# A change to a kernel

A Trainium2 kernel in raw Bass. Each change is traced through the code before it is run; then its result is given, and at the end why.

## The inputs

The reference program's inputs, by name, type and shape:

~~~text
x: float32 [3125, 256]
src: int32 [50000]
dst: int32 [50000]
L0_gnn_W: float32 [256, 256]
L0_gnn_att_src: float32 [8, 32]
L0_gnn_att_dst: float32 [8, 32]
L0_gnn_bias: float32 [256]
L0_gnn_gamma: float32 [256]
L0_gnn_beta: float32 [256]
L0_ffn_router_w: float32 [8, 256]
L0_ffn_w1: float32 [8, 682, 256]
L0_ffn_w2: float32 [8, 256, 682]
L0_ffn_w3: float32 [8, 682, 256]
L1_gnn_W: float32 [256, 256]
L1_gnn_b: float32 [256]
L1_ffn_W_fx: float32 [256, 512]
L1_ffn_b_fx: float32 [512]
L1_ffn_W_x: float32 [256, 512]
L1_ffn_b_x: float32 [512]
L1_ffn_W_slice: float32 [64, 64]
L1_ffn_b_slice: float32 [64]
L1_ffn_W_q: float32 [64, 64]
L1_ffn_W_k: float32 [64, 64]
L1_ffn_W_v: float32 [64, 64]
L1_ffn_W_out: float32 [512, 256]
L1_ffn_b_out: float32 [256]
L1_ffn_temperature: float32 [1, 8, 1, 1]
~~~

## The kernel

This version passes the check below. Parts that the changes do not touch are left out, as marked.

~~~python
from contextlib import ExitStack
import numpy as np
import concourse.bass as bass
from concourse import mybir
F32 = mybir.dt.float32
I32 = mybir.dt.int32
U32 = mybir.dt.uint32
ALU = mybir.AluOpType
ACT = mybir.ActivationFunctionType
AX = mybir.AxisListType.X
N, C, E = 3125, 256, 50000
P, NT = 125, 25
TB = 5
H, D = 8, 32
EP = 128
ET = 392
SB = 14
NB = ET // SB
Q, J = 98, 4
XW = C + H
RW = C + 2 * H
NO_ROW = ET * EP
NO_CHAIN = ET
BIG = 3e38
EPS = 1e-5
class Steps:
    def __init__(self, sem):
        self.sem, self.n, self.turn = sem, 0, None
# ... lines 29 to 32 left out
    def loop(self, turn, k):
        self.turn, self.k, self.first = turn, k, self.n
    def end(self, turns):
        assert self.n - self.first == self.k, (self.n - self.first, self.k)
        self.n, self.turn = self.first + self.k * turns, None
class Kernel:
# ... lines 39 to 41 left out
        self.steps = {e: Steps(self.sem(f"{e}_steps")) for e in ("pe", "act", "dve", "pool")}
    def sb(self, name, shape, dt=F32, ctx=None):
        return (ctx or self.ctx).enter_context(self.nc.sbuf_tensor(name, shape, dt))
    def sem(self, name):
        s = self.nc.semaphore(name)
        if self.opened is None:
            return self.ctx.enter_context(s)
        self.opened.append(self.layer.enter_context(s))
        return self.opened[-1]
    def gather_sem(self, name):
        return self.ctx.enter_context(self.nc.semaphore(name))
# ... lines 53 to 66 left out
    k.ps = [k.ctx.enter_context(k.nc.psum_tensor(f"bank{i}", [128, 512], F32)) for i in range(8)]
    k.ident = k.sb("ident", [128, 128])
    k.ones = k.sb("ones", [128, 128])
    k.res = k.sb("res", [P, NT, C])
# ... lines 71 to 73 left out
    k.node = k.sb("node", [P, NT])
    k.deg = k.sb("deg", [P, NT])
    k.main_row = k.sb("main_row", [P, NT], I32)
    k.chain_row = k.sb("chain_row", [P, NT], I32)
# ... lines 78 to 95 left out
    k.parts = k.dram("parts", [ET * EP + 1, RW])
    k.chains = k.dram("chains", [ET + 1, RW])
def index_phase(k):
    nc, st = k.nc, k.steps
    ctx = ExitStack()
    with ctx:
        sb = lambda n, s, d=F32: k.sb(n, s, d, ctx)
# ... lines 103 to 108 left out
        before = sb("before", [P, NT])
# ... lines 110 to 112 left out
        start, end, last = sb("start", [P, NT]), sb("end", [P, NT]), sb("last", [P, NT])
# ... lines 114 to 148 left out
        def _(pool):
# ... lines 150 to 161 left out
            for t in range(NT):
                pool.indirect_dma_start(out=window[:, t, :], out_offset=None, in_=k.dst_pad.rearrange("(a b) -> a b", b=EP),
                                        in_offset=bass.IndirectOffsetOnAxis(ap=tile_i[:, t:t + 1], axis=0)).then_inc(windows_in, 16)
# ... lines 165 to 236 left out
def norm_stats(k, dve, src, ready, deviations, roots):
    v, me = k.nc.vector, k.steps["dve"]
# ... lines 239 to 242 left out
    even, odd, mean, var = k.stats[:, :, 1], k.stats[:, :, 4], k.mv[:, :, 0], k.mv[:, :, 1]
# ... lines 244 to 255 left out
def project_phase(k):
    nc, st = k.nc, k.steps
    ctx = ExitStack()
    with ctx:
        sb = lambda n, s, d=F32: k.sb(n, s, d, ctx)
# ... lines 261 to 263 left out
        xn = sb("xn", [P, TB, C])
# ... lines 265 to 335 left out
def spread_phase(k):
    nc, st = k.nc, k.steps
    ctx = ExitStack()
    with ctx:
        sb = lambda n, s, d=F32: k.sb(n, s, d, ctx)
# ... lines 341 to 345 left out
        spread, turned, taken = k.sem("spread"), k.sem("s_turned"), k.sem("s_taken")
# ... lines 347 to 358 left out
        def _(pool):
            for j in range(J):
                pool.indirect_dma_start(out=firsts[:, j, :], out_offset=None, in_=k.adst_tab,
                                        in_offset=bass.IndirectOffsetOnAxis(ap=k.tile_dst[:, j:j + 1], axis=0)).then_inc(firsts_in, 16)
# ... lines 363 to 376 left out
        def _(act):
            for h in range(H):
                act.wait_ge(turned, h + 1)
                nc.scalar.copy(k.adst_e[:, :, h].rearrange("p (q j) -> p j q", j=J), k.ps[h % 4][:, 0:ET].rearrange("p (j q) -> p j q", j=J)).then_inc(taken, 1)
        @block.vector
        def _(dve):
# ... lines 383 to 385 left out
            for h in range(H):
# ... lines 387 to 389 left out
                m.then_inc(spread, 1)
def edge_phase(k, name, table, width, weighted):
    nc, st = k.nc, k.steps
# ... lines 393 to 396 left out
    R = 4
    with ctx:
        sb = lambda n, s, d=F32: k.sb(f"{name}_{n}", s, d, ctx)
        sem = lambda n: k.sem(f"{name}_{n}")
        ix = [sb(f"ix{s}", [EP, SB], I32) for s in range(R)]
# ... lines 402 to 411 left out
        ix_made, issuing = sem("ix_made"), sem("issuing")
        rows_in = [k.gather_sem(f"{name}_rows_in{s}") for s in range(R)]
# ... lines 414 to 417 left out
        weights_made, messages, sums, taken = sem("weights_made"), sem("messages"), sem("sums"), sem("taken")
        block = ctx.enter_context(nc.Block())
        @block.sync
        def _(sp):
# ... lines 422 to 424 left out
            def load(b, s, guarded=True):
                if guarded:
                    sp.wait_ge(same_made, b)
                sp.dma_start(dstb[s][:, :], dst_rows[bass.ds(b, 1), :].to_broadcast([EP, SB * EP])).then_inc(dstb_in[s], 16)
            def store(b, s, turn):
# ... lines 430 to 432 left out
                sp.dma_start(out_rows[:, bass.ds(b, 1), :, :].rearrange("e b t c -> e (b t) c"), outs[s][:, :, :]).then_inc(outs_out[s], 16)
# ... lines 434 to 445 left out
        def _(pool):
            with pool.Fori(0, NB // R) as i:
                for s in range(R):
                    b = i * R + s
                    pool.wait_ge(sums, b * SB + SB)
                    nc.gpsimd.tensor_copy(ix[s][:, :], k.src_e[:, bass.ds(b * SB, SB)]).then_inc(ix_made, 1)
                    pool.wait_ge(ix_made, b + 1)
                    pool.sem_inc(issuing, 1)
                    for t in range(SB):
                        pool.indirect_dma_start(out=rows[s][:, t, :], out_offset=None, in_=table,
                                                in_offset=bass.IndirectOffsetOnAxis(ap=ix[s][:, t:t + 1], axis=0)).then_inc(rows_in[s], 16)
        @block.vector
        def _(dve):
            v, me = nc.vector, st["dve"]
            dve.sem_inc(same_made, 1)
            with dve.Fori(0, NB // R) as i:
                if weighted:
                    me.loop(i, 2 * R)
                for s in range(R):
# ... lines 465 to 475 left out
                    dve.wait_ge(rows_in[s], 16 * SB * i + 16 * SB)
# ... lines 477 to 482 left out
                    v.tensor_tensor(shifted[:, :, :], logit[:, :, :], outs[s % 2][:, :, C + H:RW], ALU.subtract).then_inc(less_max, 1)
                    dve.wait_ge(weights_made, b + 2)
# ... lines 485 to 492 left out
        def _(pe):
            pe.sem_inc(sums, R * SB)
            with pe.Fori(0, NB // R) as i:
                for s in range(R):
                    b = i * R + s
                    if weighted:
                        pe.wait_ge(logits_made, b + 1)
                        pe.wait_ge(weights_made, b + 1)
# ... lines 501 to 507 left out
                    if not weighted:
                        pe.wait_ge(rows_in[s], 16 * SB * i + 16 * SB)
                    for t in range(SB):
                        if weighted and t % (SB // 2) == 0:
# ... lines 512 to 516 left out
        def _(act):
            act.sem_inc(taken, BK)
            act.sem_inc(weights_made, 1)
            with act.Fori(0, NB // R) as i:
                for s in range(R):
                    b = i * R + s
                    act.wait_ge(outs_free, b + 1)
                    if weighted:
                        act.wait_ge(logits_turned, b + 1)
                        nc.scalar.copy(masks[:, :], k.ps[0][0:SB * H, EP:3 * EP]).then_inc(masks_in, 1)
                        act.wait_ge(maxima_turned, b + 1)
                        nc.scalar.copy(outs[s % 2][:, :, C + H:RW], k.ps[0][:, 384:384 + SB * H].rearrange("p (t h) -> p t h", h=H)).then_inc(maxima_in, 1)
                        act.wait_ge(less_max, b + 1)
                        nc.scalar.activation(rows[s][:, :, C:C + H], shifted[:, :, :], ACT.Exp).then_inc(weights_made, 1)
# ... lines 531 to 536 stand in the diff
    w = RW if weighted else C
    with ctx:
        sb = lambda n, s, d=F32: k.sb(f"{name}c_{n}", s, d, ctx)
        sem = lambda n: k.sem(f"{name}c_{n}")
        lasts, carried = sb("lasts", [Q, J, w]), sb("carried", [Q, J, w])
        last_t = [sb(f"last_t{c}", [128, ET]) for c in range(2)]
        sum_t = [sb(f"sum_t{c}", [128, ET]) for c in range(2)]
        dummy = sb("dummy", [1, RW])
        if weighted:
# ... lines 546 to 566 stand in the diff
                me = st["pool"]
                nc.gpsimd.memset(dummy[:, 0:C + H], 0.0)
                me(pool, nc.gpsimd.memset(dummy[:, C + H:RW], -BIG))
                pool.sem_inc(dummies, 1)
                me(pool, nc.gpsimd.memset(sel[:, :], 1.0))
                me(pool, nc.gpsimd.affine_select(out=sel[:, :], in_=sel[:, :], compare_op=ALU.is_ge, fill=0.0, base=0,
# ... lines 573 to 578 stand in the diff
            for c in range(2):
                for j in range(J):
                    m = nc.tensor.transpose(k.ps[c][:, j * Q:(j + 1) * Q], lasts[:, j, c * 128:(c + 1) * 128], k.ident[0:Q, 0:Q])
                m.then_inc(turned, 1)
            if weighted:
                for c in range(2):
                    for j in range(J):
                        m = nc.tensor.transpose(k.ps[2 + c][0:H, j * Q:(j + 1) * Q], lasts[:, j, C + c * H:C + (c + 1) * H], k.ident[0:Q, 0:Q])
# ... lines 587 to 589 left out
                for c in range(2):
                    nc.tensor.matmul(k.ps[4 + c][:, 0:ET], sel[:, c * 128:(c + 1) * 128], keep[:, :], start=True, stop=True)
                    nc.tensor.matmul(k.ps[6 + c][:, 0:ET], sel[:, c * 128:(c + 1) * 128], scale[:, :], start=True, stop=True).then_inc(spread, 1)
            pe.wait_ge(scanned, 3 if weighted else 2)
            for c in range(2):
                for j in range(J):
                    m = nc.tensor.transpose(k.ps[c][0:Q, j * 128:(j + 1) * 128], sum_t[c][:, j:ET:J], k.ident[:, :])
                m.then_inc(back, 1)
            if weighted:
                for c, t in enumerate((den_c, max_c)):
                    for j in range(J):
                        m = nc.tensor.transpose(k.ps[2 + c][0:Q, j * H:(j + 1) * H], t[:, j:ET:J], k.ident[0:H, 0:H])
                    m.then_inc(back, 1)
        @block.scalar
        def _(act):
            if weighted:
                act.wait_ge(drops, 1)
                nc.scalar.activation(keep[:, :], keep[:, :], ACT.Exp).then_inc(factors, 1)
                nc.scalar.activation(scale[:, :], scale[:, :], ACT.Exp).then_inc(factors, 1)
        @block.vector
        def _(dve):
# ... lines 611 to 616 left out
            if weighted:
# ... lines 618 to 623 left out
                me(dve, v.tensor_tensor(keep[:, 1:ET], max_c[:, 0:ET - 1], max_c[:, 1:ET], ALU.subtract))
                me(dve, v.tensor_tensor(keep[:, :], keep[:, :], k.joins[0:H, :], ALU.mult))
                v.tensor_tensor(scale[:, :], max_t[:, :], max_c[:, :], ALU.subtract).then_inc(drops, 1)
# ... lines 627 to 630 left out
                for c in range(2):
                    dve.wait_ge(spread, c + 1)
                    me(dve, v.tensor_tensor(last_t[c][:, :], last_t[c][:, :], k.ps[6 + c][:, 0:ET], ALU.mult))
                    v.tensor_tensor_scan(sum_t[c][:, :], k.ps[4 + c][:, 0:ET], last_t[c][:, :], 0.0, ALU.mult, ALU.add).then_inc(scanned, 1)
# ... lines 635 to 637 left out
            for c in range(2):
                dve.wait_ge(back, c + 1)
                me(dve, v.tensor_copy(carried[:, :, c * 128:(c + 1) * 128], k.ps[c][0:Q, :].rearrange("p (j c) -> p j c", j=J)))
            if weighted:
                for c in range(2):
# ... lines 643 to 757 stand in the diff
        self.xn = k.sb(f"{name}_xn", [P, TB, C], F32, ctx)
        self.xt = k.sb(f"{name}_xt", [128, TB, 2, P], F32, ctx)
        self.made, self.turned, self.kept, self.multiplied, self.taken = (
            k.sem(f"{name}_{n}") for n in ("made", "turned", "kept", "multiplied", "taken"))
    def on_tensor(self, pe, multiply):
        pe.sem_inc(self.turned, TB)
        pe.sem_inc(self.multiplied, TB)
        with pe.Fori(0, NT // TB) as i:
            for s in range(TB):
                pe.wait_ge(self.made, i * TB + s + 1)
                pe.wait_ge(self.kept, i * TB + TB if s < 3 else i * TB + s - 2 + TB)
                for c in range(2):
                    m = self.k.nc.tensor.transpose(self.k.ps[s % 3][:, c * P:(c + 1) * P], self.xn[:, s, c * 128:(c + 1) * 128], self.k.ident[0:P, 0:P])
# ... lines 771 to 774 left out
                multiply(s).then_inc(self.multiplied, 1)
    def on_scalar(self, act):
        act.sem_inc(self.kept, TB)
        with act.Fori(0, NT // TB) as i:
            for s in range(TB):
# ... lines 780 to 786 stand in the diff
            me.loop(i, steps)
# ... lines 788 to 796 stand in the diff
            me.end(NT // TB)
def tile_of(a, t):
    return a[:, bass.ds(t, 1), :].rearrange("p a c -> p (a c)")
def normed(k, out, t):
    return k.nc.vector.tensor_scalar(out, tile_of(k.res, t), k.mv[:, bass.ds(t, 1), 0:1].rearrange("p a c -> p (a c)"),
                                     k.rstd[:, bass.ds(t, 1)], ALU.subtract, ALU.mult)
NE, HID = 8, 682
M = 128
NI = (2 * N + NE * (M - 1)) // M
HH = HID // 2
HB = [(a, b, min(128, HH - 128 * b)) for a in range(2) for b in range(3)]
def router_phase(k):
    nc, st = k.nc, k.steps
    ctx = ExitStack()
    with ctx:
        sb = lambda n, s, d=F32: k.sb(f"r_{n}", s, d, ctx)
        sem = lambda n: k.sem(f"r_{n}")
# ... lines 814 to 820 left out
        peak, idx, den = sb("peak", [P, NT]), sb("idx", [P, NT]), sb("den", [P, NT])
        tiles, tiles_i, ends, begins = sb("tiles", [P, NE]), sb("tiles_i", [P, NE], I32), sb("ends", [P, NE]), sb("begins", [P, NE])
        pos, hi, lo = sb("pos", [P, 2, NT]), sb("hi", [P, 2, NT]), sb("lo", [P, 2, NT])
        hi_i = sb("hi_i", [P, 2, NT], I32)
        before = sb("before", [P, P])
        at_lane, at_item = sb("at_lane", [P, 2 * NT, M]), sb("at_item", [P, 2 * NT, NI])
        over = sb("over", [P, NI, NE])
# ... lines 828 to 833 left out
        def _(sp):
            sp.dma_start(rw[:, :], k.a["L0_ffn_router_w"]).then_inc(rw_in, 16)
            sp.dma_start(k.x1_tab.rearrange("(p t) c -> p t c", p=P), k.res[:, :, :]).then_inc(xn_out, 16)
# ... lines 837 to 849 left out
        def _(pe):
# ... lines 851 to 864 left out
            nc.tensor.matmul(k.ps[1][0:P, 0:NT * NE], k.ones[0:P, 0:P], flat, start=True, stop=True).then_inc(counted, 1)
# ... lines 866 to 870 left out
        def _(act):
# ... lines 872 to 874 left out
            nc.scalar.activation(prob[:, :, :], prob[:, :, :], ACT.Exp).then_inc(exped, 1)
        @block.vector
        def _(dve):
# ... lines 878 to 885 left out
            def fill(t, s):
                me(dve, normed(k, q.xn[:, s, :], t))
                return v.tensor_scalar(tile_of(xn1, t), q.xn[:, s, :], 1.0, None, ALU.mult)
            def take(t, s):
# ... lines 890 to 894 left out
            v.tensor_tensor(prob[:, :, :], prob[:, :, :], wide(peak), ALU.subtract).then_inc(less_peak, 1)
# ... lines 896 to 960 left out
        sb = lambda n, s, d=F32: k.sb(f"w_{n}", s, d, ctx)
        sem = lambda n: k.sem(f"w_{n}")
# ... lines 963 to 1020 left out
def experts_phase(k):
    nc = k.nc
    ctx = ExitStack()
    with ctx:
        sb = lambda n, s, d=F32: k.sb(f"e_{n}", s, d, ctx)
        sem = lambda n: k.sem(f"e_{n}")
        ix = [sb(f"ix{s}", [M, 1], I32) for s in range(2)]
# ... lines 1028 to 1035 left out
        ix_made, issuing, x_turned, x_kept = sem("ix_made"), sem("issuing"), sem("x_turned"), sem("x_kept")
# ... lines 1037 to 1041 left out
        def _(pool):
            with pool.Fori(0, NI // 2) as i:
                for s in range(2):
# ... lines 1045 to 1048 left out
                    pool.indirect_dma_start(out=x[s][:, :], out_offset=None, in_=k.xn_tab,
                                            in_offset=bass.IndirectOffsetOnAxis(ap=ix[s][:, 0:1], axis=0)).then_inc(x_in[s], 16)
# ... lines 1051 to 1061 left out
        def _(pe):
# ... lines 1063 to 1079 left out
            def weights(w, c, e, a):
# ... lines 1081 to 1167 left out
def combine_phase(k):
    nc, st = k.nc, k.steps
    ctx = ExitStack()
    with ctx:
        sb = lambda n, s, d=F32: k.sb(f"c_{n}", s, d, ctx)
        sem = lambda n: k.sem(f"c_{n}")
        ys = sb("ys", [P, TB, 2, C])
        ix = sb("ix", [P, 2, TB], I32)
        x1_in, ix_made, issuing, rows_used = sem("x1_in"), sem("ix_made"), sem("issuing"), sem("rows_used")
        rows_in = k.gather_sem("c_rows_in")
        block = ctx.enter_context(nc.Block())
        @block.sync
        def _(sp):
            sp.dma_start(k.res[:, :, :], k.x1_tab.rearrange("(p t) c -> p t c", p=P)).then_inc(x1_in, 16)
        @block.gpsimd
        def _(pool):
            with pool.Fori(0, NT // TB) as i:
                pool.wait_ge(rows_used, i + 1)
                nc.gpsimd.tensor_copy(ix[:, 0, :], k.place[:, 0, bass.ds(i * TB, TB)])
                nc.gpsimd.tensor_copy(ix[:, 1, :], k.place[:, 1, bass.ds(i * TB, TB)]).then_inc(ix_made, 1)
                pool.wait_ge(ix_made, i + 1)
                pool.sem_inc(issuing, 1)
                for s in range(TB):
                    for j in range(2):
                        pool.indirect_dma_start(out=ys[:, s, j, :], out_offset=None, in_=k.y_tab,
                                                in_offset=bass.IndirectOffsetOnAxis(ap=ix[:, j, s:s + 1], axis=0)).then_inc(rows_in, 16)
        @block.vector
        def _(dve):
            v, me = nc.vector, st["dve"]
            dve.sem_inc(rows_used, 1)
            dve.wait_ge(x1_in, 16)
            with dve.Fori(0, NT // TB) as i:
                me.loop(i, 2)
                dve.wait_ge(rows_in, 32 * TB * i + 32 * TB)
# ... lines 1202 to 1206 left out
                dve.sem_inc(rows_used, 1)
                me.end(NT // TB)
def gnn_table_phase(k):
    nc, st = k.nc, k.steps
    ctx = ExitStack()
    with ctx:
        xn = k.sb("g_xn", [P, NT, C], F32, ctx)
        deviations, roots, made, out_done = (k.sem(f"g_{n}") for n in ("deviations", "roots", "made", "out_done"))
        block = ctx.enter_context(nc.Block())
        @block.sync
        def _(sp):
            sp.wait_ge(made, NT)
            sp.dma_start(k.xn_tab.rearrange("(p t) c -> p t c", p=P), xn[:, :, :]).then_inc(out_done, 16)
# ... lines 1220 to 1224 left out
        def _(dve):
            norm_stats(k, dve, k.res, None, deviations, roots)
            with dve.Fori(0, NT) as t:
                normed(k, tile_of(xn, t), t).then_inc(made, 1)
def gnn_node_phase(k):
    nc, st = k.nc, k.steps
    ctx = ExitStack()
    with ctx:
        sb = lambda n, s, d=F32: k.sb(f"n_{n}", s, d, ctx)
        sem = lambda n: k.sem(f"n_{n}")
        q = Turning(k, "n", ctx)
# ... lines 1236 to 1246 stand in the diff
            sp.dma_start(w[:, :, :], k.a["L1_gnn_W"].rearrange("(a p) c -> p a c", p=128)).then_inc(w_in, 16)
# ... lines 1248 to 1254 stand in the diff
            for c in range(2):
                for a in range(2):
                    m = nc.tensor.transpose(k.ps[c][:, a * 128:(a + 1) * 128], w[:, a, c * 128:(c + 1) * 128], k.ident[:, :])
                m.then_inc(w_turned, 1)
            pe.wait_ge(w_ready, 2)
            def multiply(s):
                for c in range(2):
                    m = nc.tensor.matmul(k.ps[3 + s][0:P, 0:C], q.xt[:, s, c, :], wt[:, c, :], start=(c == 0), stop=(c == 1))
                return m
            q.on_tensor(pe, multiply)
        @block.scalar
        def _(act):
            q.on_scalar(act)
# ... lines 1268 to 1274 stand in the diff
            for c in range(2):
                dve.wait_ge(w_turned, c + 1)
                v.tensor_copy(wt[:, c, :], k.ps[c][:, 0:C]).then_inc(w_ready, 1)
            dve.wait_ge(bias_in, 16)
            with dve.Fori(0, NT) as t:
                me.loop(t, 1)
                me(dve, v.scalar_tensor_tensor(out=tile_of(k.res, t), in0=bias[:, :], scalar=part[:, bass.ds(t, 1)], in1=tile_of(k.res, t), op0=ALU.mult, op1=ALU.add))
# ... lines 1282 to 1292 stand in the diff
def attention_phase(k):
    nc, st = k.nc, k.steps
    ctx = ExitStack()
    with ctx:
        sb = lambda n, s, d=F32: k.sb(f"t_{n}", s, d, ctx)
        sem = lambda n: k.sem(f"t_{n}")
# ... lines 1299 to 1308 left out
        xn = sb("xn", [P, TB, C + 1])
# ... lines 1310 to 1312 left out
        wt = sb("wt", [128, NT, NP, P])
# ... lines 1314 to 1321 left out
        made, turned, kept, logits, biased, peaked, less, exped, summed, weighed, w_turned, w_kept, added = (
            sem(n) for n in ("made", "turned", "kept", "logits", "biased", "peaked", "less", "exped", "summed", "weighed", "w_turned", "w_kept", "added"))
        mid, mid_pe, mid_act = sem("mid"), sem("mid_pe"), sem("mid_act")
        result, joined, stored = sem("result"), sem("joined"), sem("stored")
# ... lines 1326 to 1328 left out
        def _(sp):
# ... lines 1330 to 1334 left out
            sp.dma_start(b_slice[:, :, :], k.a["L1_ffn_b_slice"].rearrange("(a b c) -> a b c", a=1, b=1).to_broadcast([1, H, HD])).then_inc(small_in, 16)
            sp.dma_start(temp[:, :], k.a["L1_ffn_temperature"].rearrange("a h b c -> a (h b c)")).then_inc(small_in, 16)
            sp.dma_start(temp_b[:, :], k.a["L1_ffn_temperature"].rearrange("a h b c -> a (h b c)").to_broadcast([128, H])).then_inc(small_in, 16)
            sp.dma_start(b_out[:, :], k.a["L1_ffn_b_out"].rearrange("(a c) -> a c", a=1).to_broadcast([P, C])).then_inc(bout_in, 16)
# ... lines 1339 to 1343 left out
            with sp.Fori(0, NT // TB) as i:
                sp.wait_ge(joined, i * TB + TB)
                sp.dma_start(rows[:, bass.ds(i * TB, TB), :], k.res[:, bass.ds(i * TB, TB), :]).then_inc(stored, 16)
            sp.wait_ge(stored, 16 * (NT // TB))
        @block.gpsimd
        def _(pool):
# ... lines 1350 to 1356 left out
            g.memset(xn[:, :, C:C + 1], 1.0).then_inc(xones, 1)
            def less_peak(t, s):
                pool.wait_ge(peaked, t + 1)
                g.tensor_tensor(logit[:, s, :, :], logit[:, s, :, :], peak[:, s, :].rearrange("p (h a) -> p h a", a=1).to_broadcast([P, H, HD]), ALU.subtract).then_inc(less, 1)
            def weigh(t, s):
                pool.wait_ge(summed, t + 1)
                g.tensor_tensor(logit[:, s, :, :], logit[:, s, :, :], total[:, s, :].rearrange("p (h a) -> p h a", a=1).to_broadcast([P, H, HD]), ALU.mult).then_inc(weighed, 1)
# ... lines 1364 to 1373 left out
        def _(pe):
# ... lines 1375 to 1391 left out
            t_.matmul(k.ps[7][0:P, :], k.ones[0:1, 0:P], bias_row[:, :], start=True, stop=True).then_inc(prep_pe, 1)
            pe.wait_ge(prep, NP + 4)
            pe.wait_ge(xones, 2)
            def turn(t, s):
                pe.wait_ge(made, t + 1)
# ... lines 1397 to 1468 left out
            for t in range(NT):
                if t >= 8:
                    pe.wait_ge(joined, t - 7)
# ... lines 1472 to 1475 left out
        def _(act):
# ... lines 1477 to 1483 left out
            def exp(t, s):
                act.wait_ge(less, t + 1)
                a_.activation(logit[:, s, :, :], logit[:, s, :, :], ACT.Exp).then_inc(exped, 1)
            def keep_w(t, s):
                act.wait_ge(w_turned, t + 1)
                a_.copy(wt[:, bass.ds(t, 1), :, :].rearrange("p b a n -> p (b a n)"), X[:, 0:NP * P]).then_inc(w_kept, 1)
# ... lines 1490 to 1504 left out
            a_.activation(score[:, :, :], score[:, :, :], ACT.Exp, scale=float(HD) ** -0.5).then_inc(mid_act, 1)
        @block.vector
        def _(dve):
# ... lines 1508 to 1519 left out
            v.tensor_tensor(r, r, temp[:, :].rearrange("p (h a) -> p h a", a=1).to_broadcast([1, H, HD]), ALU.mult).then_inc(prep, 1)
            for c in range(2):
                v.tensor_tensor(w_comb[:, c, :].rearrange("p (h g) -> p h g", h=H), k.ps[4 + c][:, :].rearrange("p (h g) -> p h g", h=H),
                                temp_b[:, :].rearrange("p (h a) -> p h a", a=1).to_broadcast([128, H, HD]), ALU.mult).then_inc(prep, 1)
# ... lines 1524 to 1528 left out
            def fill(t, s):
                normed(k, xn[:, s, 0:C], t).then_inc(made, 1)
# ... lines 1531 to 1535 left out
            def add_up(t, s):
                dve.wait_ge(exped, t + 1)
                me(dve, v.tensor_reduce(total[:, s, :], logit[:, s, :, :], AX, ALU.add))
                v.reciprocal(total[:, s, :], total[:, s, :]).then_inc(summed, 1)
# ... lines 1540 to 1570 left out
            v.tensor_tensor(token[:, :, :], k.ps[3][:, :].rearrange("p (a g) -> p a g", a=NP),
                            diag[:, :].rearrange("p (b g) -> p b g", b=1).to_broadcast([128, NP, 128]), ALU.mult).then_inc(mid, 1)
# ... lines 1573 to 1581 left out
            v.tensor_tensor(score[:, :, :], score[:, :, :], apeak[:, :].rearrange("p (a b) -> p a b", b=1).to_broadcast([128, NP, HD]), ALU.subtract).then_inc(mid_act, 1)
# ... lines 1583 to 1585 left out
            for d in range(2):
                rows = slice(64 * d, 64 * d + 64)
                m = v.tensor_tensor(attn[rows, :, 64 * d:64 * d + 64], score[rows, :, :],
                                    asum[rows, :].rearrange("p (a b) -> p a b", b=1).to_broadcast([64, NP, HD]), ALU.mult)
# ... lines 1590 to 1598 left out
            me(dve, v.tensor_tensor(k.res[:, :, :], k.res[:, :, :], b_out[:, :].rearrange("p (a c) -> p a c", a=1).to_broadcast([P, NT, C]), ALU.add))
            for t in range(NT):
                dve.wait_ge(result, t + 1)
                v.tensor_tensor(k.res[:, t, :], k.res[:, t, :], k.ps[t % 8][0:P, 0:C], ALU.add).then_inc(joined, 1)
def build(nc, out, **arrays):
    ctx = ExitStack()
    with ctx:
# ... lines 1606 to 1608 left out
        with ExitStack() as gat:
            k.adst_e = k.sb("adst_e", [EP, ET, H], F32, gat)
            with ExitStack() as projecting:
                k.xh = k.sb("xh", [P, NT, RW], F32, projecting)
                index_phase(k)
                project_phase(k)
                spread_phase(k)
# ... lines 1616 to 1621 stand in the diff
        k.open_layer()
        router_phase(k)
        with ExitStack() as moe:
            k.w1t, k.w3t = (k.sb(n, [128, 2, NE, HID], F32, moe) for n in ("w1t", "w3t"))
            k.w2t = k.sb("w2t", [128, 6, NE, C], F32, moe)
            weights_phase(k)
            experts_phase(k)
        combine_phase(k)
        k.close_layer()
# ... lines 1631 to 1638 stand in the diff
def kernel(**inputs):
    import numpy as _np
    import concourse.bacc as _bacc
    from concourse import mybir as _mybir
    from concourse.bass_utils import run_bass_kernel_spmd as _run
# ... lines 1644 to 1653 left out
~~~

## The check

Each version is built for the chip and then run in the instruction-level simulator with its race detector on. The run must end, and the outputs must be finite and agree with the reference within bounds. A version can fail by a data race, a semaphore race, a deadlock, NaN or inf, wrong values, a read of memory that it has not written, or a refusal by the build. The simulator fills memory that was never written with NaN and refuses most reads of bytes that still belong to an earlier tile.

## Change 1, to the kernel above

~~~diff
--- before.py
+++ after.py
@@ -531,6 +531,10 @@
                     for t in range(SB):
                         act.wait_ge(sums, b * SB + t + 1 + R * SB)
                         nc.scalar.copy(outs[s % 2][:, t, 0:sums_w], k.ps[1 + t % BK][:, 0:sums_w]).then_inc(taken, 1)
+def gather_rows(pool, into, table, row, rows_in):
+    for t in range(NT):
+        pool.indirect_dma_start(out=into[:, t, :], out_offset=None, in_=table,
+                                in_offset=bass.IndirectOffsetOnAxis(ap=row[:, t:t + 1], axis=0)).then_inc(rows_in, 16)
 def chain_phase(k, name, weighted):
     nc, st = k.nc, k.steps
     ctx = ExitStack()
@@ -546,21 +550,22 @@
             den_t, max_t, den_c, max_c, neg, keep, scale = (sb(n, [H, ET]) for n in ("den_t", "max_t", "den_c", "max_c", "neg", "keep", "scale"))
             sel = sb("sel", [H, C])
         lasts_in, dummies, sel_made, turned = sem("lasts_in"), sem("dummies"), sem("sel_made"), sem("turned")
+        dummies_out = sem("dummies_out")
         drops, factors, spread, scanned, back, rows_made, stored = (sem(n) for n in ("drops", "factors", "spread", "scanned", "back", "rows_made", "stored"))
         block = ctx.enter_context(nc.Block())
         @block.sync
         def _(sp):
-            sp.dma_start(lasts[:, :, :], k.parts[0:ET * EP, :].rearrange("(q j e) c -> q j e c", q=Q, j=J)[:, :, EP - 1, 0:w]).then_inc(lasts_in, 16)
             if weighted:
                 sp.wait_ge(dummies, 1)
-                sp.dma_start(k.parts[NO_ROW:NO_ROW + 1, :], dummy[:, :]).then_inc(stored, 16)
-                sp.dma_start(k.chains[NO_CHAIN:NO_CHAIN + 1, :], dummy[:, :]).then_inc(stored, 16)
+                sp.dma_start(k.parts[NO_ROW:NO_ROW + 1, :], dummy[:, :]).then_inc(dummies_out, 16)
+                sp.dma_start(k.chains[NO_CHAIN:NO_CHAIN + 1, :], dummy[:, :]).then_inc(dummies_out, 16)
+            sp.dma_start(lasts[:, :, :], k.parts[0:ET * EP, :].rearrange("(q j e) c -> q j e c", q=Q, j=J)[:, :, EP - 1, 0:w]).then_inc(lasts_in, 16)
             if weighted:
                 sp.dma_start(k.xh[:, :, 0:XW], k.xh_tab.rearrange("(p t) c -> p t c", p=P)).then_inc(stored, 16)
                 sp.dma_start(k.xh[:, :, XW:RW], k.adst_tab.rearrange("(p t) c -> p t c", p=P)).then_inc(stored, 16)
             sp.wait_ge(rows_made, 1)
             sp.dma_start(k.chains[0:ET, 0:w].rearrange("(q j) c -> q j c", j=J), carried[:, :, :]).then_inc(stored, 16)
-            sp.wait_ge(stored, 80 if weighted else 16)
+            sp.wait_ge(stored, 48 if weighted else 16)
         @block.gpsimd
         def _(pool):
             if weighted:
@@ -573,6 +578,8 @@
                                                  pattern=[[1, C]], channel_multiplier=-D))
                 nc.gpsimd.affine_select(out=sel[:, :], in_=sel[:, :], compare_op=ALU.is_ge, fill=0.0, base=D - 1,
                                         pattern=[[-1, C]], channel_multiplier=D).then_inc(sel_made, 1)
+                pool.wait_ge(dummies_out, 32)
+            gather_rows(pool, k.mains, k.parts[:, :], k.main_row, k.mains_in)
         @block.tensor
         def _(pe):
             pe.wait_ge(lasts_in, 16)
@@ -643,115 +650,110 @@
                     dve.wait_ge(back, c + 3)
                     me(dve, v.tensor_copy(carried[:, :, C + c * H:C + (c + 1) * H], k.ps[2 + c][0:Q, 0:J * H].rearrange("p (j h) -> p j h", j=J)))
             dve.sem_inc(rows_made, 1)
-def gather_nodes(k, pool, width, main, chain, ix, sems):
-    nc = k.nc
-    ix_made, issuing, rows_in, rows_used = sems
-    with pool.Fori(0, NT // TB) as i:
-        pool.wait_ge(rows_used, i + 1)
-        nc.gpsimd.tensor_copy(ix[:, 0, :], k.main_row[:, bass.ds(i * TB, TB)])
-        nc.gpsimd.tensor_copy(ix[:, 1, :], k.chain_row[:, bass.ds(i * TB, TB)]).then_inc(ix_made, 1)
-        pool.wait_ge(ix_made, i + 1)
-        pool.sem_inc(issuing, 1)
-        for s in range(TB):
-            pool.indirect_dma_start(out=main[:, s, :], out_offset=None, in_=k.parts[:, :],
-                                    in_offset=bass.IndirectOffsetOnAxis(ap=ix[:, 0, s:s + 1], axis=0)).then_inc(rows_in, 16)
-            pool.indirect_dma_start(out=chain[:, s, :], out_offset=None, in_=k.chains[:, :],
-                                    in_offset=bass.IndirectOffsetOnAxis(ap=ix[:, 1, s:s + 1], axis=0)).then_inc(rows_in, 16)
 def gat_node_phase(k):
     nc, st = k.nc, k.steps
     ctx = ExitStack()
+    BODIES = NT // TB
     with ctx:
         sb = lambda n, s, d=F32: k.sb(f"gn_{n}", s, d, ctx)
         sem = lambda n: k.sem(f"gn_{n}")
-        main, chain = sb("main", [P, TB, RW]), sb("chain", [P, TB, RW])
-        ix = sb("ix", [P, 2, TB], I32)
+        main = k.mains
+        chain = sb("chain", [P, NT, RW])
         own0, own = sb("own0", [P, NT, H]), sb("own", [P, NT, H])
-        top, den, tmp = sb("top", [P, TB, H]), sb("den", [P, TB, H]), sb("tmp", [P, TB, H])
-        wt = sb("wt", [P, 3, TB, H])
+        top, tmp = sb("top", [P, NT, H]), sb("tmp", [P, NT, H])
+        den = sb("den", [P, NT, H])
+        wt = sb("wt", [P, 3, NT, H])
         rowv = sb("rowv", [P, 3, C])
         mean, var = sb("mean", [P, C]), sb("var", [P, C])
-        sq = sb("sq", [P, NT, C])
-        rows_in = k.gather_sem("gn_rows_in")
-        ix_made, issuing, rows_used, vecs_in, gaps, weights = (sem(n) for n in ("ix_made", "issuing", "rows_used", "vecs_in", "gaps", "weights"))
-        all_made, summed, centred, squared, spread_s, dev, root, beta_in = (sem(n) for n in ("all_made", "summed", "centred", "squared", "spread", "dev", "root", "beta_in"))
+        chains_in = k.gather_sem("gn_chains_in")
+        vecs_in, gaps, weights, weights_made, own_made, joined, summed, centred, squared, dev, root = (
+            sem(n) for n in ("vecs_in", "gaps", "weights", "weights_made", "own_made", "joined", "summed", "centred", "squared", "dev", "root"))
         block = ctx.enter_context(nc.Block())
-        feat = k.xh[:, :, 0:C]
+        sq = chain
         @block.sync
         def _(sp):
             for i, name in enumerate(("L0_gnn_bias", "L0_gnn_gamma", "L0_gnn_beta")):
                 sp.dma_start(rowv[:, i, :], k.a[name].rearrange("(a c) -> a c", a=1).to_broadcast([P, C])).then_inc(vecs_in, 16)
         @block.gpsimd
         def _(pool):
-            pool.sem_inc(rows_used, 1)
-            gather_nodes(k, pool, RW, main, chain, ix, (ix_made, issuing, rows_in, rows_used))
+            gather_rows(pool, chain, k.chains[:, :], k.chain_row, chains_in)
             pool.wait_ge(vecs_in, 48)
-            nc.gpsimd.tensor_tensor(k.res[:, :, :], k.res[:, :, :], rowv[:, 2:3, :].to_broadcast([P, NT, C]), ALU.add).then_inc(beta_in, 1)
+            pool.wait_ge(weights_made, 1)
+            for i in range(BODIES):
+                tiles = slice(i * TB, (i + 1) * TB)
+                node = k.xh[:, tiles, 0:C]
+                heads = node.rearrange("p t (h d) -> p t h d", h=H)
+                st["pool"](pool, nc.gpsimd.tensor_tensor(heads, heads, wt[:, 2, tiles, :].rearrange("p t (h a) -> p t h a", a=1).to_broadcast([P, TB, H, D]), ALU.mult))
+                nc.gpsimd.tensor_tensor(node, node, rowv[:, 0:1, :].to_broadcast([P, TB, C]), ALU.add).then_inc(own_made, 1)
         @block.scalar
         def _(act):
-            with act.Fori(0, NT // TB) as i:
-                act.wait_ge(gaps, i + 1)
-                nc.scalar.activation(wt[:, :, :, :], wt[:, :, :, :], ACT.Exp).then_inc(weights, 1)
-            act.wait_ge(centred, 1)
-            nc.scalar.activation(sq[:, :, :], feat, ACT.Square).then_inc(squared, 1)
+            act.wait_ge(gaps, 1)
+            nc.scalar.activation(wt[:, :, :, :], wt[:, :, :, :], ACT.Exp).then_inc(weights, 1)
+            for i in range(BODIES):
+                act.wait_ge(centred, i + 1)
+                nc.scalar.activation(sq[:, i * TB:(i + 1) * TB, 0:C], k.xh[:, i * TB:(i + 1) * TB, 0:C], ACT.Square).then_inc(squared, 1)
             act.wait_ge(dev, 1)
             nc.scalar.activation(var[:, :], var[:, :], ACT.Sqrt).then_inc(root, 1)
-        def over_nodes(bank, tile):
-            ones = k.ones[0:P, 0:P]
-            nc.tensor.matmul(bank, ones, tile[:, 0, 0:C], start=True, stop=False)
-            with nc.tensor.Fori(1, NT - 1) as t:
-                nc.tensor.matmul(bank, ones, tile[:, bass.ds(t, 1), 0:C].rearrange("p a c -> p (a c)"), start=False, stop=False)
-            nc.tensor.matmul(bank, ones, tile[:, NT - 1, 0:C], start=False, stop=True).then_inc(summed, 1)
         @block.tensor
         def _(pe):
-            pe.wait_ge(all_made, 1)
-            over_nodes(k.ps[0][0:P, 0:C], k.xh)
-            pe.wait_ge(squared, 1)
-            over_nodes(k.ps[1][0:P, 0:C], sq)
+            for bank, made, tile in ((k.ps[0], joined, k.xh), (k.ps[1], squared, sq)):
+                for t in range(NT):
+                    if t % TB == 0:
+                        pe.wait_ge(made, t // TB + 1)
+                    m = nc.tensor.matmul(bank[0:P, 0:C], k.ones[0:P, 0:P], tile[:, t, 0:C], start=(t == 0), stop=(t == NT - 1))
+                m.then_inc(summed, 1)
         @block.vector
         def _(dve):
             v, me = nc.vector, st["dve"]
             me(dve, v.tensor_tensor(own0[:, :, :], k.xh[:, :, C:C + H], k.xh[:, :, C + H:RW], ALU.add))
             me(dve, v.scalar_tensor_tensor(out=own[:, :, :], in0=own0[:, :, :], scalar=0.2, in1=own0[:, :, :], op0=ALU.mult, op1=ALU.max))
+            m1, m2 = main[:, :, C + H:RW], chain[:, :, C + H:RW]
+            dve.wait_ge(k.mains_in, 16 * NT)
+            me(dve, v.tensor_tensor(tmp[:, :, :], m1, own[:, :, :], ALU.max))
+            dve.wait_ge(chains_in, 16 * NT)
+            me(dve, v.tensor_tensor(top[:, :, :], tmp[:, :, :], m2, ALU.max))
+            v.tensor_tensor(wt[:, 0, :, :], m1, top[:, :, :], ALU.subtract)
+            v.tensor_tensor(wt[:, 1, :, :], m2, top[:, :, :], ALU.subtract)
+            v.tensor_tensor(wt[:, 2, :, :], own[:, :, :], top[:, :, :], ALU.subtract).then_inc(gaps, 1)
+            dve.wait_ge(weights, 1)
+            v.tensor_tensor(den[:, :, :], wt[:, 0, :, :], main[:, :, C:C + H], ALU.mult)
+            me(dve, v.tensor_tensor(tmp[:, :, :], wt[:, 1, :, :], chain[:, :, C:C + H], ALU.mult))
+            me(dve, v.tensor_tensor(den[:, :, :], den[:, :, :], tmp[:, :, :], ALU.add))
+            me(dve, v.tensor_tensor(den[:, :, :], den[:, :, :], wt[:, 2, :, :], ALU.add))
+            me(dve, v.reciprocal(den[:, :, :], den[:, :, :]))
+            me(dve, v.tensor_tensor(wt[:, :, :, :], wt[:, :, :, :], den[:, :, :].rearrange("p (a t) h -> p a t h", a=1).to_broadcast([P, 3, NT, H]), ALU.mult))
+            dve.sem_inc(weights_made, 1)
+            with dve.Fori(0, BODIES) as i:
+                me.loop(i, 2)
+                tiles = bass.ds(i * TB, TB)
+                for j, a in enumerate((main[:, tiles, 0:C], chain[:, tiles, 0:C])):
+                    a = a.rearrange("p t (h d) -> p t h d", h=H)
+                    m = v.tensor_tensor(a, a, wt[:, j, tiles, :].rearrange("p t (h a) -> p t h a", a=1).to_broadcast([P, TB, H, D]), ALU.mult)
+                me(dve, m)
+                me(dve, v.tensor_tensor(main[:, tiles, 0:C], main[:, tiles, 0:C], chain[:, tiles, 0:C], ALU.add))
+                dve.wait_ge(own_made, i + 1)
+                v.tensor_tensor(k.xh[:, tiles, 0:C], k.xh[:, tiles, 0:C], main[:, tiles, 0:C], ALU.add).then_inc(joined, 1)
+                me.end(BODIES)
             dve.wait_ge(vecs_in, 48)
-            with dve.Fori(0, NT // TB) as i:
-                me.loop(i, 11)
-                dve.wait_ge(rows_in, 32 * TB * i + 32 * TB)
-                mine = own[:, bass.ds(i * TB, TB), :]
-                m1, m2 = main[:, :, C + H:RW], chain[:, :, C + H:RW]
-                me(dve, v.tensor_tensor(top[:, :, :], m1, m2, ALU.max))
-                me(dve, v.tensor_tensor(top[:, :, :], top[:, :, :], mine, ALU.max))
-                v.tensor_tensor(wt[:, 0, :, :], m1, top[:, :, :], ALU.subtract)
-                v.tensor_tensor(wt[:, 1, :, :], m2, top[:, :, :], ALU.subtract)
-                v.tensor_tensor(wt[:, 2, :, :], mine, top[:, :, :], ALU.subtract).then_inc(gaps, 1)
-                dve.wait_ge(weights, i + 1)
-                v.tensor_tensor(den[:, :, :], wt[:, 0, :, :], main[:, :, C:C + H], ALU.mult)
-                me(dve, v.tensor_tensor(tmp[:, :, :], wt[:, 1, :, :], chain[:, :, C:C + H], ALU.mult))
-                me(dve, v.tensor_tensor(den[:, :, :], den[:, :, :], tmp[:, :, :], ALU.add))
-                me(dve, v.tensor_tensor(den[:, :, :], den[:, :, :], wt[:, 2, :, :], ALU.add))
-                me(dve, v.reciprocal(den[:, :, :], den[:, :, :]))
-                me(dve, v.tensor_tensor(wt[:, :, :, :], wt[:, :, :, :], den[:, :, :].rearrange("p (a t) h -> p a t h", a=1).to_broadcast([P, 3, TB, H]), ALU.mult))
-                node = k.xh[:, bass.ds(i * TB, TB), 0:C]
-                for j, t in enumerate((main[:, :, 0:C], chain[:, :, 0:C], node)):
-                    t = t.rearrange("p t (h d) -> p t h d", h=H)
-                    m = v.tensor_tensor(t, t, wt[:, j, :, :].rearrange("p t (h a) -> p t h a", a=1).to_broadcast([P, TB, H, D]), ALU.mult)
-                me(dve, m)
-                me(dve, v.tensor_tensor(node, node, main[:, :, 0:C], ALU.add))
-                me(dve, v.tensor_tensor(node, node, chain[:, :, 0:C], ALU.add))
-                me(dve, v.tensor_tensor(node, node, rowv[:, 0:1, :].to_broadcast([P, TB, C]), ALU.add))
-                dve.sem_inc(rows_used, 1)
-                me.end(NT // TB)
-            dve.sem_inc(all_made, 1)
+            me(dve, v.tensor_tensor(k.res[:, :, :], k.res[:, :, :], rowv[:, 2:3, :].to_broadcast([P, NT, C]), ALU.add))
             dve.wait_ge(summed, 1)
             me(dve, v.tensor_scalar(mean[:, :], k.ps[0][0:P, 0:C], 1.0 / N, None, ALU.mult))
-            v.tensor_tensor(feat, feat, mean[:, :].rearrange("p (a c) -> p a c", a=1).to_broadcast([P, NT, C]), ALU.subtract).then_inc(centred, 1)
+            def over(row):
+                return row.rearrange("p (a c) -> p a c", a=1).to_broadcast([P, TB, C])
+            for i in range(BODIES):
+                feat = k.xh[:, i * TB:(i + 1) * TB, 0:C]
+                v.tensor_tensor(feat, feat, over(mean[:, :]), ALU.subtract).then_inc(centred, 1)
             dve.wait_ge(summed, 2)
             v.tensor_scalar(var[:, :], k.ps[1][0:P, 0:C], 1.0 / N, EPS, ALU.mult, ALU.add).then_inc(dev, 1)
             dve.wait_ge(root, 1)
             me(dve, v.reciprocal(var[:, :], var[:, :]))
             me(dve, v.tensor_tensor(var[:, :], var[:, :], rowv[:, 1, :], ALU.mult))
-            me(dve, v.tensor_tensor(feat, feat, var[:, :].rearrange("p (a c) -> p a c", a=1).to_broadcast([P, NT, C]), ALU.mult))
-            dve.wait_ge(beta_in, 1)
-            me(dve, v.tensor_tensor(k.res[:, :, :], k.res[:, :, :], feat, ALU.add))
+            for i in range(BODIES):
+                tiles = slice(i * TB, (i + 1) * TB)
+                feat = k.xh[:, tiles, 0:C]
+                me(dve, v.tensor_tensor(feat, feat, over(var[:, :]), ALU.mult))
+                m = v.tensor_tensor(k.res[:, tiles, :], k.res[:, tiles, :], feat, ALU.add)
+            me(dve, m)
 class Turning:
     def __init__(self, k, name, ctx):
         self.k = k
@@ -780,7 +782,7 @@
                 act.wait_ge(self.turned, i * TB + s + 1 + TB)
                 act.wait_ge(self.multiplied, i * TB + s + 1)
                 self.k.nc.scalar.copy(self.xt[:, s, :, :].rearrange("p a n -> p (a n)"), self.k.ps[s % 3][:, 0:2 * P]).then_inc(self.kept, 1)
-    def on_vector(self, dve, fill, take, steps=0, rows_free=None):
+    def on_vector(self, dve, fill, take, steps=0):
         me = self.k.steps["dve"]
         dve.sem_inc(self.taken, TB)
         with dve.Fori(0, NT // TB) as i:
@@ -788,9 +790,6 @@
             for s in range(TB):
                 dve.wait_ge(self.turned, i * TB + s + 1)
                 fill(i * TB + s, s).then_inc(self.made, 1)
-            if rows_free is not None:
-                dve.wait_ge(self.made, i * TB + TB)
-                dve.sem_inc(rows_free, 1)
             for s in range(TB):
                 dve.wait_ge(self.multiplied, i * TB + s + 1 + TB)
                 take(i * TB + s, s).then_inc(self.taken, 1)
@@ -1236,11 +1235,9 @@
         w, wt = sb("w", [128, 2, C]), sb("wt", [128, 2, C])
         bias = sb("bias", [P, C])
         inv, part = sb("inv", [P, NT]), sb("part", [P, NT])
-        main, chain = sb("main", [P, TB, RW]), sb("chain", [P, TB, RW])
-        ix = sb("ix", [P, 2, TB], I32)
+        chain = sb("chain", [P, NT, RW])
         w_in, bias_in, w_turned, w_ready = sem("w_in"), sem("bias_in"), sem("w_turned"), sem("w_ready")
-        gathering = sem("ix_made"), sem("issuing"), k.gather_sem("n_rows_in"), sem("rows_used")
-        rows_in, rows_used = gathering[2:]
+        chains_in = k.gather_sem("n_chains_in")
         block = ctx.enter_context(nc.Block())
         @block.sync
         def _(sp):
@@ -1248,7 +1245,7 @@
             sp.dma_start(bias[:, :], k.a["L1_gnn_b"].rearrange("(a c) -> a c", a=1).to_broadcast([P, C])).then_inc(bias_in, 16)
         @block.gpsimd
         def _(pool):
-            gather_nodes(k, pool, C, main, chain, ix, gathering)
+            gather_rows(pool, chain, k.chains[:, :], k.chain_row, chains_in)
         @block.tensor
         def _(pe):
             pe.wait_ge(w_in, 16)
@@ -1268,7 +1265,6 @@
         @block.vector
         def _(dve):
             v, me = nc.vector, st["dve"]
-            dve.sem_inc(rows_used, 1)
             me(dve, v.tensor_scalar(inv[:, :], k.deg[:, :], 1.0, None, ALU.add))
             me(dve, v.reciprocal(inv[:, :], inv[:, :]))
             me(dve, v.tensor_tensor(part[:, :], inv[:, :], k.deg[:, :], ALU.mult))
@@ -1282,11 +1278,12 @@
                 me.end(NT)
             def fill(t, s):
                 if s == 0:
-                    dve.wait_ge(rows_in, t * 32 + 32 * TB)
-                return v.tensor_tensor(q.xn[:, s, :], main[:, s, 0:C], chain[:, s, 0:C], ALU.add)
+                    dve.wait_ge(chains_in, t * 16 + 16 * TB)
+                    dve.wait_ge(k.mains_in, 16 * NT)
+                return v.tensor_tensor(q.xn[:, s, :], tile_of(k.mains, t)[:, 0:C], tile_of(chain, t)[:, 0:C], ALU.add)
             def take(t, s):
                 return v.scalar_tensor_tensor(out=tile_of(k.res, t), in0=k.ps[3 + s][0:P, 0:C], scalar=inv[:, bass.ds(t, 1)], in1=tile_of(k.res, t), op0=ALU.mult, op1=ALU.add)
-            q.on_vector(dve, fill, take, rows_free=rows_used)
+            q.on_vector(dve, fill, take)
 HD = 64
 NP = H * HD // 128
 HG = H * HD
@@ -1616,6 +1613,7 @@
             edge_phase(k, "gat", k.xh_tab, XW, True)
         with ExitStack() as gat:
             k.xh = k.sb("xh_back", [P, NT, RW], F32, gat)
+            k.mains, k.mains_in = k.sb("gat_mains", [P, NT, RW], F32, gat), k.gather_sem("gat_mains_in")
             chain_phase(k, "gat", True)
             gat_node_phase(k)
         k.close_layer()
@@ -1631,8 +1629,10 @@
         k.open_layer()
         gnn_table_phase(k)
         edge_phase(k, "gnn", k.xn_tab, C, False)
-        chain_phase(k, "gnn", False)
-        gnn_node_phase(k)
+        with ExitStack() as gnn:
+            k.mains, k.mains_in = k.sb("gnn_mains", [P, NT, RW], F32, gnn), k.gather_sem("gnn_mains_in")
+            chain_phase(k, "gnn", False)
+            gnn_node_phase(k)
         attention_phase(k)
         k.close_layer()
 _INS = ['x','src','dst','L0_gnn_W','L0_gnn_att_src','L0_gnn_att_dst','L0_gnn_bias','L0_gnn_gamma','L0_gnn_beta','L0_ffn_router_w','L0_ffn_w1','L0_ffn_w2','L0_ffn_w3','L1_gnn_W','L1_gnn_b','L1_ffn_W_fx','L1_ffn_b_fx','L1_ffn_W_x','L1_ffn_b_x','L1_ffn_W_slice','L1_ffn_b_slice','L1_ffn_W_q','L1_ffn_W_k','L1_ffn_W_v','L1_ffn_W_out','L1_ffn_b_out','L1_ffn_temperature']
~~~

### Trace

1. The diff, in its order.
   - `gather_rows`: 25 static indirect DMAs into `into[:, t, :]`, each adding 16 to one semaphore.
   - `chain_phase` sync: `lasts` moves below the dummy stores, which now use `dummies_out`; the final `stored` count changes from 80 to 48.
   - `chain_phase` pool: waits for `dummies_out` at 32 if weighted, then gathers `k.mains` on `k.mains_in`.
   - `gather_nodes` goes, with `ix`, `ix_made`, `issuing`, `rows_used`.
   - `gat_node_phase`: full-width `chain`, `top`, `den`, `wt`; `sq = chain`; new `chains_in`, `weights_made`, `own_made`, `joined`; pool scales own rows; PE uses banks 0 and 1.
   - `Turning.on_vector`: `rows_free` removed.
   - `gnn_node_phase`: full-width `chain`, waits in `fill` on `chains_in` and `k.mains_in`.
   - `build`: allocates `k.mains` around both chain and node phases.

2. `chain_phase` counts. Weighted `stored` now receives two xh loads and one `carried` store: 3 x 16 = 48. Unweighted it receives only the store: 16. `dummies_out` receives two stores, 32. Sync waits for `dummies`, incremented by pool after its memsets, before `lasts`; pool needs nothing from `lasts_in` to get there. No cycle forms. `dummy` may be freed at the end, since pool waited for 32.

3. Who writes the gathered rows? `k.parts` rows 0 to 50175 come from the earlier edge block, and row NO_ROW comes from the dummy store, behind `pool.wait_ge(dummies_out, 32)`. In the unweighted phase the dummy rows remain from the first layer, and columns C:RW likewise. Within `chain_phase` nothing else writes `parts`, so the overlapping `lasts` read is read against read. `chains` is stored and waited through `stored` before the node phase gathers it.

4. Is `k.mains` safe across the block boundary? It is allocated in the `gat` or `gnn` stack before the chain phase's tensors and outlives the node phase. Its semaphore is a `gather_sem`, entered in `k.ctx`, with names `gat_mains_in` and `gnn_mains_in` used once each. GAT's DVE waits for `16 * NT` = 400, the sum of all 25 gathers. No smaller wait on it exists.

5. Space. Mains, chain and xh are 25 x 272 x 4 = 27200 bytes each, and `res` is 25600. These plus the small tensors are far from the roughly 208 KiB the Trainium skill's SBUF page gives as usable. The new operands on pool are all SBUF; matmul outputs are 256 fp32 in one bank.

6. GAT weights. `tmp` is written and stepped, then `chains_in` at 400 is the full total, then `top` is stepped. `gaps` goes to 1, ACT exponentiates all of `wt`, and `weights` goes to 1. The den chain is stepped; `weights_made` rises after the stepped multiply. -3e38 minus `top` stays finite here, and `top` is at least `own`.

7. GAT bodies. At i = 0, pool multiplies xh tiles 0 to 4 by `wt[:, 2]`, steps, adds the bias, and sets `own_made` to 1. DVE uses two `me` calls, matching `me.loop(i, 2)`, waits for `own_made` at 1, adds and sets `joined` to 1. At i = 2 the values are 3 and tiles 10 to 14; at i = 4 they are 5 and tiles 20 to 24. Pool touches xh columns 0:C only after `weights_made`, when the own0 reads of C:RW are disjoint anyway. The bias operand is covered by `vecs_in` at 48, the full three loads.

8. Does `sq = chain` overwrite live data? ACT's first Square waits for `centred` at 1, and DVE issues that after `summed` at 1. PE reaches `summed` only past `joined` at 5, so all five chain reads are complete. PE reads squares behind `squared` t // TB + 1. The final DVE multiply of `feat` follows `root`, which is on ACT's queue behind the Squares; the Trainium skill's PSUM page states ACT's queue is strict FIFO. `res` gets beta with a step before the final add. This part closes.

9. GNN node phase. Pool runs `gather_rows(pool, chain, k.chains[:, :], k.chain_row, chains_in)`: 25 gathers issued with no wait between them, all incrementing `chains_in` by 16. DVE's `fill` at s == 0 runs `dve.wait_ge(chains_in, t * 16 + 16 * TB)`. With t = 0 that is 80; with t = 10 it is 240; with t = 20 it is 400.

10. Does 80 mean that gathers 0 to 4 have landed? Gathers 5 to 24 may be in flight on the same semaphore. Each gather's 16 comes as one increment from each of 16 engines. Suppose gather 4 has delivered 15 and gather 5 has delivered 1: 64 + 15 + 1 = 80, and the wait passes while part of `chain[:, 4, :]` is unwritten. The Trainium skill's DMA page describes exactly this for in-flight DMAs sharing one semaphore and says to use one per in-flight slot. The same holds at 160, 240 and 320; only 400 is unambiguous.

11. Does another line close it? `dve.wait_ge(k.mains_in, 16 * NT)` covers a different set of gathers, issued earlier on the pool queue. Completion of those says nothing about the chain gathers. The DMA page also states that completion is not ordered across the 16 engines. The old code waited `t * 32 + 32 * TB`, also a partial number, but pool was held by `rows_used` until body i was consumed, so at each wait the value was the sum of everything issued. That hold was removed with `rows_free`, `ix_made` and `issuing`. The printed passing loops in edge and combine keep such a total too: 16 x 14 per slot, and 32 x 5 per gated body.

12. Removal of `rows_free` otherwise. `made`, `turned`, `multiplied` and `taken` keep their waits; `steps` stays 0. `tile_of(k.mains, t)[:, 0:C]` reads landed rows at 400. Buffers are no longer reused, so no write-after-read remains.

13. Weighing. The GAT half appears ordered, with full-total waits. The GNN half contains four partial waits, 80 to 320, on one semaphore fed by 25 ungated gathers, so different increments can meet each of them. The resulting early read of `chain` is a consequence of that ambiguous wait, and the wait itself should be what the detector names. The remaining chance of a pass lies in the simulator treating gathers of one pool queue as finishing in order. The forecast is a semaphore race.

Verdict before the run: it fails with a semaphore race (chance of passing: 20 in 100).

### Result

The version failed with a semaphore race.

~~~text
SemaphoreRace: DVE (I-6315) waits for semaphore $154 n_chains_in >= 80, which can be met by Pool (I-6066) (incremented it to 16), Pool (I-6069) (incremented it to 32), Pool (I-6072) (incremented it to 48), Pool (I-6075) (incremented it to 64), Pool (I-6078) (incremented it to 80) and also by Pool (I-6126) (incremented it to 336), Pool (I-6129) (incremented it to 352), Pool (I-6132) (incremented it to 368), Pool (I-6135) (incremented it to 384), Pool (I-6138) (incremented it to 400): on hardware the wait may pass after either.
~~~

## Trying a fix

Step 10 found this: the wait for `n_chains_in >= 80` counts the gathers that bring it to 16 through 80, but those that bring it to 336 through 400 can meet it too. The repair needs the full total, 400; the other printed waits of `gather_rows` already have it.

~~~diff
--- before.py
+++ after.py
@@ -1279,5 +1279,5 @@
             def fill(t, s):
                 if s == 0:
-                    dve.wait_ge(chains_in, t * 16 + 16 * TB)
+                    dve.wait_ge(chains_in, 16 * NT)
                     dve.wait_ge(k.mains_in, 16 * NT)
                 return v.tensor_tensor(q.xn[:, s, :], tile_of(k.mains, t)[:, 0:C], tile_of(chain, t)[:, 0:C], ALU.add)
~~~

At 400 every one of the 25 increments of 16 is counted, so no other set of gathers can meet the wait, and no read of `chain` precedes its data. The gathers wait for nothing from DVE, so no deadlock arises. The sums and space stay the same. The GNN node phase or the attention phase after it may still hide a fault, but `k.mains_in` already uses the same form, and the GAT half was traced as ordered. Chance of passing: 88 in 100.

The patched version passed the check.

The run confirms that waiting for the full 400 removes the race message with all gathers still ungated; the patched version was not run on a chip. The patch cures the fault. It gives up the overlap in which the first bodies of `fill` could run while later `chain` gathers were in flight. The full total is needed only while all 25 gathers share one semaphore: with a semaphore for each batch of five, a wait for 80 on each would be exact too; that was not run. No other printed wait on a `gather_rows` semaphore needs mending.

## Why change 1 failed

An intermediate count on a semaphore shared by DMAs in flight does not tell which data has landed: the rule is in the Trainium skill's DMA page. It reports stale partitions on trn2 in such a case, so this kernel could read stale rows of `chain` on a chip too; it was not run on one. Before the change, `pool.wait_ge(rows_used, i + 1)` kept each count equal to the total issued.

The trace in hindsight. Steps 9 to 11 decided it, and they hold. Step 12 is wrong in one detail: the diff removes one wait on `made`, DVE's `dve.wait_ge(self.made, i * TB + TB)`, which stood before the `rows_free` increment. PE's wait on `made` stays, the patched version also lacks the removed one, and the fault is not there. The step's last sentence holds only for the gathered rows in `k.mains` and `chain`: `q.xn` is still reused in each body, behind DVE's wait on `turned`. The result settles the doubt left in step 13: the detector does not accept the issue order of the gathers as an order of completion. The patched version keeps the GAT code and the `k.mains_in` wait, which agrees with steps 4 to 8 in the simulator only. Step 3's claim that `parts` is filled by the earlier edge block rests partly on left-out lines.

To carry over. When a change removes the hold that kept DMAs to one batch at a time, check every wait on their shared semaphore: each increment that it does not count must be ordered after the wait, or after the increments that it does count. Here nothing orders the 25 gathers so, and on their one semaphore only `16 * NT` is safe.
